# Carrying the attention residual through the second token-sum buffer as x1 divided by the FFN gate, in place of a separate store and reload of x1

A Trainium2 kernel in raw Bass, reviewed for correctness before it was run.

## The reference

~~~python
import numpy as np
import jax
import jax.numpy as jnp
def _softmax(x, axis=-1):
    return jax.nn.softmax(x, axis=axis)
def _gelu(x):
    return jax.nn.gelu(x, approximate=True)
def _silu(x):
    return jax.nn.silu(x)
def _sigmoid(x):
    return jax.nn.sigmoid(x)
def _layernorm(x, axis=-1, eps=1e-05):
    m = jnp.mean(x, axis=axis, keepdims=True)
    v = jnp.var(x, axis=axis, keepdims=True)
    return (x - m) / jnp.sqrt(v + eps)
def _scatter_add(tgt, idx, src, axis=0):
    return tgt.at[idx].add(src)
def _segment_sum(src, seg, n):
    return jax.ops.segment_sum(src, seg, n)
kernel_name = 'mk_adaln_d1_jaxref_r8_2445a7'
def setup_inputs(seed: int=0):
    np.random.seed(seed)
    _w = jnp.asarray
    def _L0_attn_setup():
        import jax, jax.numpy as jnp
        import numpy as np
        EPS = 1e-15
        HEAD_DIM = 32
        PAD_VAL = 1.0
        key = jax.random.key(seed)
        k1, k2, k3, k4 = jax.random.split(key, 4)
        B, N, C = (2, 512, 256)
        s = 1.0 / np.sqrt(C).astype(np.float32)
        x = jax.random.normal(k1, (B, N, C), jnp.float32)
        w_qkv = jax.random.normal(k2, (3 * C, C), jnp.float32) * s
        w_proj = jax.random.normal(k3, (C, C), jnp.float32) * s
        b_proj = jax.random.normal(k4, (C,), jnp.float32) * 0.01
        return {'x': x, 'w_qkv': w_qkv, 'w_proj': w_proj, 'b_proj': b_proj}
    _L0_attn_in = _L0_attn_setup()
    def _L0_ffn_setup():
        import jax, jax.numpy as jnp
        import numpy as np
        H = 256
        M = 176
        E = 32
        TOPK = 6
        G = 8
        TOPK_G = 4
        SH = 2
        B, S = (1, 128)
        key = jax.random.key(seed)
        ks = jax.random.split(key, 9)
        sc = 0.02
        return {'x': jax.random.normal(ks[0], (B, S, H), dtype=jnp.float32), 'w_router': jax.random.normal(ks[1], (H, E), dtype=jnp.float32) * sc, 'corr_bias': jax.random.normal(ks[2], (E,), dtype=jnp.float32) * 0.1, 'gate_w': jax.random.normal(ks[3], (E, H, M), dtype=jnp.float32) * sc, 'up_w': jax.random.normal(ks[4], (E, H, M), dtype=jnp.float32) * sc, 'down_w': jax.random.normal(ks[5], (E, M, H), dtype=jnp.float32) * sc, 'sh_gate_w': jax.random.normal(ks[6], (H, M * SH), dtype=jnp.float32) * sc, 'sh_up_w': jax.random.normal(ks[7], (H, M * SH), dtype=jnp.float32) * sc, 'sh_down_w': jax.random.normal(ks[8], (M * SH, H), dtype=jnp.float32) * sc}
    _L0_ffn_in = _L0_ffn_setup()
    _L0_c = _w((lambda *s: np.random.randn(*s).astype(np.float32) * 0.05)(2, 256))
    _L0_wmod = _w((lambda *s: np.random.randn(*s).astype(np.float32) * 0.05)(256, 6 * 256) * 256 ** (-0.5))
    _d = {'L0_attn_x': _L0_attn_in['x'], 'L0_attn_w_qkv': _L0_attn_in['w_qkv'], 'L0_attn_w_proj': _L0_attn_in['w_proj'], 'L0_attn_b_proj': _L0_attn_in['b_proj'], 'L0_ffn_w_router': _L0_ffn_in['w_router'], 'L0_ffn_corr_bias': _L0_ffn_in['corr_bias'], 'L0_ffn_gate_w': _L0_ffn_in['gate_w'], 'L0_ffn_up_w': _L0_ffn_in['up_w'], 'L0_ffn_down_w': _L0_ffn_in['down_w'], 'L0_ffn_sh_gate_w': _L0_ffn_in['sh_gate_w'], 'L0_ffn_sh_up_w': _L0_ffn_in['sh_up_w'], 'L0_ffn_sh_down_w': _L0_ffn_in['sh_down_w'], 'L0_c': _L0_c, 'L0_wmod': _L0_wmod}
    _x0 = _d['L0_attn_x']
    _d['L0_attn_x'] = jax.random.normal(jax.random.fold_in(jax.random.key(seed), 1), (2, 1024, 256), dtype=_x0.dtype)
    del _x0
    return _d
def reference(L0_attn_x, L0_attn_w_qkv, L0_attn_w_proj, L0_attn_b_proj, L0_ffn_w_router, L0_ffn_corr_bias, L0_ffn_gate_w, L0_ffn_up_w, L0_ffn_down_w, L0_ffn_sh_gate_w, L0_ffn_sh_up_w, L0_ffn_sh_down_w, L0_c, L0_wmod):
    def _L0_attn_ref(x, w_qkv, w_proj, b_proj):
        import jax, jax.numpy as jnp
        import numpy as np
        EPS = 1e-15
        HEAD_DIM = 32
        PAD_VAL = 1.0
        B, N, C = x.shape
        d = HEAD_DIM
        h = C // d
        qkv = (x @ w_qkv.T).reshape(B, N, 3, C)
        q, k, v = (qkv[:, :, 0], qkv[:, :, 1], qkv[:, :, 2])
        def to_heads(t):
            return t.reshape(B, N, h, d).transpose(0, 2, 3, 1)
        q = jax.nn.relu(to_heads(q))
        k = jax.nn.relu(to_heads(k))
        v = to_heads(v)
        v_pad = jnp.pad(v, ((0, 0), (0, 0), (0, 1), (0, 0)), constant_values=PAD_VAL)
        vk = jnp.einsum('bhen,bhdn->bhed', v_pad, k)
        out = jnp.einsum('bhed,bhdn->bhen', vk, q)
        out = out[:, :, :-1] / (out[:, :, -1:] + EPS)
        out = out.reshape(B, C, N).transpose(0, 2, 1)
        return out @ w_proj.T + b_proj
    def _L0_ffn_ref(x, w_router, corr_bias, gate_w, up_w, down_w, sh_gate_w, sh_up_w, sh_down_w):
        import jax, jax.numpy as jnp
        import numpy as np
        H = 256
        M = 176
        E = 32
        TOPK = 6
        G = 8
        TOPK_G = 4
        SH = 2
        B, S = (1, 128)
        b, s, h = x.shape
        xf = x.reshape(-1, h)
        T = xf.shape[0]
        logits = xf @ w_router
        scores = jax.nn.sigmoid(logits)
        sfc = scores + corr_bias
        grp = sfc.reshape(T, G, E // G)
        top2, _ = jax.lax.top_k(grp, 2)
        group_scores = top2.sum(-1)
        _, gidx = jax.lax.top_k(group_scores, TOPK_G)
        group_mask = jax.nn.one_hot(gidx, G, dtype=jnp.float32).sum(axis=1) > 0
        score_mask = jnp.repeat(group_mask, E // G, axis=1)
        masked = jnp.where(score_mask, sfc, -jnp.inf)
        _, topk_idx = jax.lax.top_k(masked, TOPK)
        topk_w = jnp.take_along_axis(scores, topk_idx, axis=1)
        combine = jnp.zeros((T, E), dtype=x.dtype).at[jnp.arange(T)[:, None], topk_idx].add(topk_w)
        g = jnp.einsum('th,ehm->etm', xf, gate_w)
        u = jnp.einsum('th,ehm->etm', xf, up_w)
        eo = jnp.einsum('etm,emh->eth', jax.nn.silu(g) * u, down_w)
        routed = jnp.einsum('te,eth->th', combine, eo)
        shared = jax.nn.silu(xf @ sh_gate_w) * (xf @ sh_up_w) @ sh_down_w
        return (routed + shared).reshape(b, s, h)
    x = L0_attn_x
    mod = (_silu(L0_c) @ L0_wmod).reshape(L0_c.shape[0], 6, 1, -1)
    sa, ca, ga, sb, cb, gb = (mod[:, 0], mod[:, 1], mod[:, 2], mod[:, 3], mod[:, 4], mod[:, 5])
    ga = (2 * (ga >= 0) - 1) * jnp.maximum(jnp.abs(ga), 0.25)
    gb = (2 * (gb >= 0) - 1) * jnp.maximum(jnp.abs(gb), 0.25)
    h = _layernorm(x, axis=-1) * (1 + ca) + sa
    x = x + ga * _L0_attn_ref(h, L0_attn_w_qkv, L0_attn_w_proj, L0_attn_b_proj)
    h = _layernorm(x, axis=-1) * (1 + cb) + sb
    x = x + gb * _L0_ffn_ref(h, L0_ffn_w_router, L0_ffn_corr_bias, L0_ffn_gate_w, L0_ffn_up_w, L0_ffn_down_w, L0_ffn_sh_gate_w, L0_ffn_sh_up_w, L0_ffn_sh_down_w)
    return x
_drawn_inputs = setup_inputs
def setup_inputs(seed=0):
    import zlib
    import numpy as np
    out = dict(_drawn_inputs(seed))
    spreads = {}
    factors = {'L0_attn_w_qkv': 4.927,
     'L0_attn_w_proj': 4.499,
     'L0_attn_b_proj': 8.0,
     'L0_ffn_w_router': 8.0,
     'L0_ffn_corr_bias': 8.0,
     'L0_ffn_gate_w': 8.0,
     'L0_ffn_up_w': 8.0,
     'L0_ffn_down_w': 8.0,
     'L0_ffn_sh_gate_w': 8.0,
     'L0_ffn_sh_up_w': 8.0,
     'L0_ffn_sh_down_w': 8.0,
     'L0_c': 3.778,
     'L0_wmod': 3.798}
    for name, (base, spread) in spreads.items():
        noise = np.random.default_rng([zlib.crc32(name.encode()), seed]).standard_normal(out[name].shape)
        drawn = base * np.exp(spread * noise) if base else spread * noise
        out[name] = jnp.asarray(drawn.astype(out[name].dtype))
    for name, factor in factors.items():
        out[name] = (out[name] * factor).astype(out[name].dtype)
    return out
~~~

## The kernel before

This version passed the check below.

Parts that the change does not touch are left out, as marked.

~~~python
def build_block(nc, x_in, w_qkv, w_proj, b_proj, w_router, corr_bias, gate_w, up_w, down_w,
                sh_gate_w, sh_up_w, sh_down_w, cond, w_mod, out):
    import concourse.bass as bass
    from concourse import mybir
    from contextlib import ExitStack
    f32, i32, u32, bf16 = mybir.dt.float32, mybir.dt.int32, mybir.dt.uint32, mybir.dt.bfloat16
    ALU, ACT, AX = mybir.AluOpType, mybir.ActivationFunctionType, mybir.AxisListType
    P = 128
    B, N, C = x_in.shape
    T = B * N
    NT = T // P
    TB = NT // B
    GT = 4
    NG = TB // GT
    W = GT * P
    KC = C // P
    HD = 32
    NH = C // HD
    HH = NH // KC
    VE = HD + 1
    E, _, M = gate_w.shape
    M2 = 2 * M
    KD = M // 2
    SM = sh_gate_w.shape[1]
    SC = [(a, min(P, SM - a)) for a in range(0, SM, P)]
    TOPK, G, TOPG = 6, 8, 4
    EG = E // G
    NBLK = (T * TOPK - E) // P + E + 1
    TURNS = -(-NBLK // 4)
    FEWEST = T * TOPK // P // 4 - 1
    MAP_W = P + 8
    XW = C + 2 * E
    REC = E + 1
    PAIR_ROWS = T * E
    LN_EPS, DIV_EPS, GUARD = 1e-5, 1e-15, 0.25
    LOW = -1.5e38
    x_v = x_in.rearrange("b (p i) c -> p b i c", p=P)
    out_v = out.rearrange("b (p i) c -> p b i c", p=P)
    ctx = ExitStack()
    with ctx:
        def sb(name, shape, dt=f32):
            return ctx.enter_context(nc.sbuf_tensor(name, shape, dt))
        def sem(name):
            return ctx.enter_context(nc.semaphore(name))
        def shared_part(region, width):
            at = [0]
            def take(n):
                a = at[0]
                at[0] += n
                assert at[0] <= width, (at[0], width)
                return region[:, a:a + n]
            return take
        pair_rows = nc.dram_tensor("pair_rows", (PAIR_ROWS, XW), f32).ap()
        gb_dram = nc.dram_tensor("gate_rows", (1, B * C), f32).ap()
        x1_dram = nc.dram_tensor("x1_rows", (T, C), f32).ap()
        token_sums = [nc.dram_tensor(f"token_sums{a}", (T, C), f32).ap() for a in range(2)]
        x1_tiles = x1_dram.rearrange("(b p i) c -> p b i c", b=B, p=P)
        sums_v = [a.rearrange("(b p i) c -> p b i c", b=B, p=P) for a in token_sums]
        EARLY = 24
        gate_up = sb("gate_up", [P, E * KC * M2])
        gu_v = gate_up[:, :].rearrange("p (e k m) -> p e k m", e=E, k=KC)
        down = sb("down", [P, 2 * E * C])
        dn_v = down[:, :].rearrange("p (m f) -> p m f", m=2)
        XH = sb("XH", [P, NT, XW])
        X = XH[:, :, 0:C]
        score_cols = XH[:, :, C:C + E]
        tok_buf = sb("tok_buf", [P, NT * C])
        xn = tok_buf[:, :].rearrange("p (i c) -> p i c", i=NT)
        h2T = tok_buf[:, :].rearrange("p (b k n) -> p b k n", b=B, k=KC)
        sh_gu = sb("sh_gu", [P, 2, KC, SM])
        sh_dn = sb("sh_dn", [P, len(SC), C])
        router = sb("router", [P, KC, E])
        sT = sb("sT", [P, len(SC), W])
        sh_rows = sb("sh_rows", [P, 2, C])
        zeros = sh_rows[:, :, :].rearrange("p s c -> p (s c)")[:, 0:XW]
        own_expert = sb("own_expert", [P, P])[:, :]
        dest = sb("dest", [P, 4], i32)
# ... lines 78 to 134 left out
        R = 4
# ... lines 136 to 138 left out
        part = shared_part(tok_buf[:, NT * C // 2:], NT * C // 2)
        yw = part(R * C).rearrange("p (s c) -> p s c", s=R)
        act_g = part(2 * M).rearrange("p (s m) -> p s m", s=2)
        act = part(2 * M).rearrange("p (s m) -> p s m", s=2)
        rec = part(R * REC).rearrange("p (s w) -> p s w", s=R)
        pair_weight = part(R)
        map_i = down[96:97, 0:2 * MAP_W + 1].bitcast(i32)
        assert KD <= 96
        gb_again = gate_up[:, 2 * NT * C:2 * NT * C + B * C].rearrange("p (b c) -> p b c", b=B)
        sums = gate_up[:, 0:2 * NT * C].rearrange("p (a i c) -> p a i c", a=2, i=NT)
        banks = [ctx.enter_context(nc.psum_tensor(f"bank{i}", [P, 512], f32)) for i in range(8)]
        filled = [sem(f"bank{i}_filled") for i in range(8)]
        drained = [sem(f"bank{i}_drained") for i in range(8)]
        ld_c, ld_mod, ld_qkv, ld_proj, ld_route, ld_sh = (sem("ld_" + n) for n in ("c", "mod", "qkv", "proj", "route", "shared"))
        ld_mod_rows = sem("ld_mod_rows")
        ld_x = [sem(f"ld_x{i}") for i in range(NT // GT)]
        ld_early, ld_late = sem("ld_early_weights"), sem("ld_late_weights")
        consts, ident_ready = sem("constants_ready"), sem("identity_ready")
        pool_passed = sem("pool_passed_waits")
        dve_own, pool_own = sem("dve_own_steps"), sem("pool_own_steps")
        var_ready, rstd_ready, xn_ready, xb_ready = (sem(n) for n in ("var_ready", "rstd_ready", "xn_ready", "xb_ready"))
        cs_ready, wpT_ready, kv_used = (
            sem(n) for n in ("csB_ready", "gated_projection_ready", "keys_values_used"))
        var2_ready, rstd2_ready, h2_ready = (sem(n) for n in ("var2_ready", "rstd2_ready", "h2_ready"))
        x1_stored = [sem(f"x1_stored{g}") for g in range(NT // GT)]
        x1_back = sem("x1_back")
        sel_ready, recs_ready, dispatched = (sem(n) for n in ("chosen_ready", "rows_ready", "rows_dispatched"))
        zeros_ready, sums_clear, heads_clear = sem("zeros_ready"), sem("token_sums_clear"), sem("segment_heads_clear")
        dest_ready = sem("destinations_ready")
        sh_stored = [sem(f"shared_rows_stored{s}") for s in range(2)]
        mapf_ready = sem("map_columns_ready")
        gb_ready, gb_stored, gb_back = sem("gate_rows_ready"), sem("gate_rows_stored"), sem("gate_rows_back")
        rec_loaded = [sem(f"block_records_loaded{s}") for s in range(R)]
        x_loaded = [sem(f"block_rows_loaded{s}") for s in range(R)]
        weight_ready = sem("pair_weight_ready")
        scattered = [sem(f"scattered{s}") for s in range(R)]
        x_turned, xT_copied, gu_done, silu_done, act_done, act_turned, aT_copied, y_done, y_scaled = (
            sem(n) for n in ("x_turned", "xT_copied", "gate_up_done", "silu_done", "act_done", "act_turned", "aT_copied", "y_done", "y_scaled"))
        OT = 2
        POOL_ADDS = (1, 3, 5, 6)
        fetched = [sem(f"sums_fetched{g}") for g in range(NT // OT)]
        pool_added, out_ready, stored = sem("gpsimd_sums_added"), sem("out_ready"), sem("out_stored")
        use = {}
        uses = [0] * 8
        def plan(key, bank):
            uses[bank] += 1
            use[key] = bank, uses[bank]
        def plan_modulation(b):
            for s in range(2):
                plan(("mod", b, s), 2 + s)
        def plan_projection():
# ... lines 190 to 205 left out
        def plan_attend(b):
            for i in range(TB):
                plan(("o", b, i), 2 + i % 2)
                plan(("oT", b, i), i % 2)
                plan(("proj", b, i), 4 + i % 2)
            if b == 0:
                for k in range(KC):
# ... lines 213 to 286 left out
        def await_computed(eng, key):
            eng.wait_ge(full(key), use[key][1])
        def await_read(eng, key):
            eng.wait_ge(free(key), use[key][1])
        def wait(eng, s, value):
# ... lines 292 to 318 left out
        def _(sp):
# ... lines 320 to 328 left out
            for g in range(2, NT // GT):
                sp.dma_start(X[:, g * GT:(g + 1) * GT, :], x_v[:, g // NG, g % NG * GT:(g % NG + 1) * GT, :]).then_inc(ld_x[g], 16)
            sp.dma_start(router[:, :, :], w_router.rearrange("(k p) e -> p k e", p=P)).then_inc(ld_route, 16)
            sp.dma_start(bias_bc[:, :], corr_bias.partition_broadcast(P)).then_inc(ld_route, 16)
            for a, w in enumerate((sh_gate_w, sh_up_w)):
                sp.dma_start(sh_gu[:, a, :, :], w.rearrange("(k p) m -> p k m", p=P)).then_inc(ld_sh, 16)
            for m, (a, n) in enumerate(SC):
                sp.dma_start(sh_dn[0:n, m, :], sh_down_w[a:a + n, :]).then_inc(ld_sh, 16)
            sp.wait_ge(zeros_ready, 1)
            sp.dma_start(token_sums[1].rearrange("(p n) c -> p n c", p=P),
                         zeros[:, 0:C].unsqueeze(1).broadcast_to([P, NT, C])).then_inc(sums_clear, 16)
            def load_gate_up(e0, e1, s):
                for a, w in enumerate((gate_w, up_w)):
                    for k in range(KC):
                        sp.dma_start(gu_v[:, e0:e1, k, a * M:(a + 1) * M],
                                     w[e0:e1, k * P:(k + 1) * P, :].rearrange("e p m -> p e m")).then_inc(s, 16)
            for e in range(0, EARLY, 8):
                load_gate_up(e, e + 8, ld_early)
            sp.dma_start(pair_rows.rearrange("(r e) w -> r e w", e=E)[0:P],
                         zeros[:, :].unsqueeze(1).broadcast_to([P, E, XW])).then_inc(heads_clear, 16)
            sp.wait_ge(gb_ready, B)
            sp.dma_start(gb_dram, gate_rows[0:1, :]).then_inc(gb_stored, 16)
            for b in range(B):
                for g in range(NG):
                    for i in range(GT - 2, GT):
                        await_read(sp, ("proj", b, g * GT + i))
                    t = b * TB + g * GT
                    sp.dma_start(x1_tiles[:, b, g * GT:(g + 1) * GT, :], X[:, t:t + GT, :]).then_inc(x1_stored[t // GT], 16)
            sp.wait_ge(h2_ready, NT)
            sp.wait_ge(gb_stored, 16)
            for m in range(2):
                sp.dma_start(dn_v[0:KD, m, :].rearrange("p (e c) -> p e c", e=E),
                             down_w[:, m * KD:(m + 1) * KD, :].rearrange("e p c -> p e c")).then_inc(ld_late, 16)
            SP = mybir.EngineType.SP
            sp.wait_ge(recs_ready, 2 * B)
            sp.wait_ge(mapf_ready, 1)
            load_gate_up(EARLY, E, ld_late)
            await_read(sp, ("map",))
            sp.wait_ge(dispatched, 16 * NT * TOPK)
            def load_rows(c, col):
# ... lines 369 to 374 left out
            def step(turn, last):
                cols = load_values(sp, SP, 1, turn, 0)
                for c in range(R):
                    n = R * turn + c
                    if not last:
                        sp.wait_ge(x_turned, n + 1)
                        load_rows(c, cols[c + R])
                    if first(n):
                        load_records(c, cols[c])
                    if not last or c + 1 < R:
                        if not isinstance(n, int) or n + 1 >= R:
                            sp.wait_ge(dest_ready, n + 2 - R)
                        load_records((c + 1) % R, cols[c + 1])
                if isinstance(turn, int) and turn == 0:
                    for g in range(NT // GT):
                        t = g * GT
                        sp.dma_start(X[:, t:t + GT, :], x1_tiles[:, t // TB, t % TB:t % TB + GT, :]).then_inc(x1_back, 16)
            last_turn = blocks(sp, step)
            def fetch_sums(a, g):
                t = g * OT
                sp.dma_start(sums[:, a, t:t + OT, :], sums_v[a][:, t // TB, t % TB:t % TB + OT, :]).then_inc(fetched[g], 16)
            early = 2
            for a in range(2):
                for s in range(a, R, 2):
                    sp.wait_ge(scattered[s], 16 * last_turn + 16)
                for g in range(early):
                    fetch_sums(a, g)
                if a == 0:
                    sp.dma_start(gb_again.rearrange("p b c -> p (b c)"), gb_dram.partition_broadcast(P)).then_inc(gb_back, 16)
            for g in range(early, NT // OT):
                for a in range(2):
                    fetch_sums(a, g)
            for g in range(NT // OT):
                t = g * OT
                sp.wait_ge(out_ready, g + 1)
                sp.dma_start(out_v[:, t // TB, t % TB:t % TB + OT, :], X[:, t:t + OT, :]).then_inc(stored, 16)
            sp.wait_ge(stored, 16 * NT // OT)
        @program.gpsimd
        def _(pool):
            done = [0]
            def link(ins):
                done[0] += 1
                ins.then_inc(pool_own, 1)
                pool.wait_ge(pool_own, done[0])
            nc.gpsimd.memset(sh_rows[:, :, :], 0.0).then_inc(zeros_ready, 1)
            link(nc.gpsimd.memset(ident[:, :], 0.0))
            nc.gpsimd.affine_select(out=ident[:, :], in_=ident[:, :], compare_op=ALU.not_equal, fill=1.0,
                                    base=0, pattern=[[-1, P]], channel_multiplier=1).then_inc(ident_ready, 1)
            link(nc.gpsimd.memset(minus_half[:, :], -0.5))
            def power(out_ap, var_ap, n):
                link(nc.gpsimd.tensor_scalar(out_ap, var_ap, LN_EPS, None, ALU.add))
                return nc.gpsimd.tensor_tensor(out_ap, out_ap, minus_half[:, 0:n], ALU.pow)
            def first_deviation(g):
                a, z = g * GT, (g + 1) * GT
                pool.wait_ge(var_ready, z)
                power(rstd[:, a:z], mv[:, a:z, 1], GT).then_inc(rstd_ready, 1)
            first_deviation(0)
            link(nc.gpsimd.memset(ones_bf[:, :], 1.0))
            nc.gpsimd.affine_select(out=tri[:, :], in_=ones_bf[:, :], compare_op=ALU.is_gt, fill=0.0,
                                    base=0, pattern=[[1, P]], channel_multiplier=-1).then_inc(consts, 1)
            nc.gpsimd.iota(iota_e[:, :], [[1, E]], base=0, channel_multiplier=0,
                           allow_small_or_imprecise_dtypes=True).then_inc(consts, 1)
            nc.gpsimd.iota(iota_p[:, :], [[1, 1]], base=0, channel_multiplier=1,
                           allow_small_or_imprecise_dtypes=True).then_inc(consts, 1)
            nc.gpsimd.memset(vv[:, :, :, HD:VE], 1.0).then_inc(consts, 1)
            link(nc.gpsimd.memset(XH[:, :, C + E:XW], 0.0))
            for b in range(B):
                last = nc.gpsimd.iota(XH[:, b * TB:(b + 1) * TB, C + E:C + E + 1].bitcast(i32), [[1, TB]],
# ... lines 443 to 445 left out
            nc.gpsimd.iota(iota_n[:, :], [[P, NT]], base=0, channel_multiplier=0,
                           allow_small_or_imprecise_dtypes=True).then_inc(consts, 1)
            nc.gpsimd.memset(nd, 0.0).then_inc(consts, 1)
            link(nc.gpsimd.memset(later[:, :, :], 1.0))
            nc.gpsimd.memset(later[:, :, 0:1], 0.0).then_inc(consts, 1)
            for g in range(1, NT // GT):
                first_deviation(g)
            pool.wait_ge(wpT_ready, 1)
            for t in range(NT):
                pool.wait_ge(xn_ready, t + 1)
                nc.gpsimd.tensor_tensor(X[:, t, :], X[:, t, :], bga[:, t // TB, :], ALU.add).then_inc(xb_ready, 1)
            def second_deviation(b, g):
                a = b * TB + g * GT
                pool.wait_ge(var2_ready, a + GT)
                power(rstd2[:, a:a + GT], mv2[:, a:a + GT, 1], GT).then_inc(rstd2_ready, 1)
            def dispatch(a, z):
                for n in range(a, z):
                    t, k = n // TOPK, n % TOPK
                    pool.wait_ge(recs_ready, t // GT + 1)
                    nc.gpsimd.indirect_dma_start(
                        out=pair_rows, out_offset=bass.IndirectOffsetOnAxis(ap=rows_i[:, t, k:k + 1], axis=0),
                        in_=XH[:, t, :], in_offset=None).then_inc(dispatched, 16)
            second_deviation(0, 0)
            second_deviation(0, 1)
            pool.wait_ge(heads_clear, 16)
            dispatch(0, 25)
            second_deviation(1, 0)
            dispatch(25, 32)
            second_deviation(1, 1)
            dispatch(32, NT * TOPK)
            pool.wait_ge(sums_clear, 16)
            for s in range(2):
                pool.wait_ge(sh_stored[s], 16 * (NT // 2))
            def scatter(c, n, turns):
                pool.wait_ge(y_scaled, n + 1)
                pool.wait_ge(dest_ready, n + 1)
                wait(pool, scattered[(c - 2) % R], 16 * turns)
                pool.sem_inc(pool_passed, 1)
                nc.gpsimd.indirect_dma_start(
                    out=token_sums[c % 2], out_offset=bass.IndirectOffsetOnAxis(ap=dest[:, c:c + 1], axis=0),
                    in_=yw[:, c, :], in_offset=None, bounds_check=T - 1, oob_is_err=False,
                    compute_op=ALU.add).then_inc(scattered[c], 16)
            def step(turn, last):
                for c in range(R):
                    n = R * turn + c
                    if not first(n):
                        scatter((c - 1) % R, n - 1, turn + (c == R - 1))
                    if last and c == R - 1:
                        scatter(c, n, turn + 1)
            blocks(pool, step)
            for g in POOL_ADDS:
                pool.wait_ge(fetched[g], 32)
                total = sums[:, 0, g * OT:(g + 1) * OT, :]
                nc.gpsimd.tensor_tensor(total, total, sums[:, 1, g * OT:(g + 1) * OT, :], ALU.add).then_inc(pool_added, 1)
        @program.scalar
        def _(act_e):
            ps = await_result(act_e, ("c",))
            nc.scalar.activation(csT, ps[:, 0:KC * B].rearrange("p (k b) -> p k b", k=KC),
                                 ACT.Silu).then_inc(free(("c",)), 1)
            for g in range(2 * KC):
                key = ("wT", g)
                ps = await_result(act_e, key)
                n = 3 * C // 2
                nc.scalar.activation(wT[:, g // 2, (g % 2) * n:(g % 2 + 1) * n], ps[:, 0:n], ACT.Copy).then_inc(free(key), 1)
            def tokens(b, g):
                for k in range(KC):
                    key = ("hT", b, g, k)
                    ps = await_result(act_e, key)
                    if b == 0 and g == 0 and k == 0:
                        await_read(act_e, ("modT",))
                    nc.scalar.activation(hT[:, k, :], ps[:, :], ACT.Identity, bias=modT[:, k, b:b + 1],
                                         scale=modT[:, KC + k, b:b + 1]).then_inc(free(key), 1)
# ... lines 518 to 544 left out
            def attend(b):
                for i in range(TB):
                    key = ("oT", b, i)
                    ps = await_result(act_e, key)
                    if i >= 2:
                        await_computed(act_e, ("proj", b, i - 2))
                    nc.scalar.activation(oT[:, i % 2], ps[:, 0:C].rearrange("p (k n) -> p k n", k=KC),
                                         ACT.Copy).then_inc(free(key), 1)
# ... lines 553 to 555 left out
                if i == 2:
                    tokens(1, 0)
                if i == 4:
                    queries(1, 0, 0)
                if i == 6:
                    queries(1, 0, 1)
            def load_sigmoid():
                nc.scalar.activation(sigmoid_table[:, :], iota_p[:, :], ACT.Sigmoid)
            def turned(b, g):
                for k in range(KC):
                    key = ("h2T", b, g, k)
                    ps = await_result(act_e, key)
                    nc.scalar.activation(h2T[:, b, k, g * W:(g + 1) * W], ps[:, :], ACT.Copy).then_inc(free(key), 1)
            def scores(b, g):
                key = ("router", b, g)
                ps = await_result(act_e, key)
                t = b * TB + g * GT
                nc.scalar.activation(score_cols[:, t:t + GT, :], ps[:, 0:GT * E].rearrange("p (i e) -> p i e", i=GT),
                                     ACT.Sigmoid).then_inc(free(key), 1)
            def hidden(b, g):
                for m, (a, n) in enumerate(SC):
                    key = ("sg", b, g, m)
                    ps = await_result(act_e, key)
                    if (b, g) != (0, 0) and m == 0:
                        await_computed(act_e, ("sd", b, g * GT - 1) if g else ("sd", b - 1, TB - 1))
                    nc.scalar.activation(sT[0:n, m, :], ps[0:n, :], ACT.Silu).then_inc(free(key), 1)
            def shared_rows(b, g):
                for i in range(g * GT, (g + 1) * GT):
                    t = b * TB + i
                    key = ("sd", b, i)
                    ps = await_result(act_e, key)
                    if t == 0:
                        act_e.wait_ge(sums_clear, 16)
                        act_e.wait_ge(heads_clear, 16)
                    wait(act_e, sh_stored[t % 2], 16 * (t // 2))
                    nc.scalar.activation(sh_rows[:, t % 2, :], ps[:, 0:C], ACT.Copy).then_inc(free(key), 1)
                    await_read(act_e, key)
                    act_e.dma_start(sums_v[0][:, b, i, :], sh_rows[:, t % 2, :]).then_inc(sh_stored[t % 2], 16)
            head(0, 0)
            tiles(0, 0)
            head(0, 1)
            tiles(0, 1)
# ... lines 598 to 632 left out
            def weigh(c, n):
# ... lines 634 to 637 left out
                nc.scalar.activation(yw[:, c, :], banks[4 + c % 2][:, 0:C], ACT.Copy,
                                     scale=pair_weight[:, c:c + 1]).then_inc(y_scaled, 1)
            await_read(act_e, ("map",))
            silu(0, 0)
            def step(turn, last):
# ... lines 643 to 653 left out
        def _(dve):
# ... lines 655 to 665 left out
            def link_free(ins, key):
                ins.then_inc(free(key), 1)
                await_read(dve, key)
            V = nc.vector
            def first_norm(g):
# ... lines 671 to 674 left out
            def normalise(g):
                dve.wait_ge(rstd_ready, g + 1)
                dve.wait_ge(var_ready, (g + 1) * GT)
                for t in range(g * GT, (g + 1) * GT):
                    V.tensor_scalar(xn[:, t, :], X[:, t, :], mv[:, t, 0:1], rstd[:, t:t + 1],
                                    ALU.subtract, ALU.mult).then_inc(xn_ready, 1)
            first_norm(0)
            normalise(0)
            await_read(dve, ("c",))
            V.tensor_copy(csB, csT.unsqueeze(3).broadcast_to([P, KC, B, P])).then_inc(cs_ready, 1)
            ps = await_result(dve, ("modT",))
            link(V.tensor_copy(modT[:, 0:KC, :], ps[:, 0:KC * B].rearrange("p (k b) -> p k b", k=KC)))
# ... lines 687 to 692 left out
            for b in range(B):
                for s in range(2):
# ... lines 695 to 697 left out
                    src = ps[:, 0:C] if s == 0 else ps[:, C:2 * C]
                    other = ps[:, C:2 * C] if s == 0 else ps[:, 0:C]
                    link(V.tensor_scalar(rows[:, b, 3, :], src, -1.0, GUARD, ALU.mult, ALU.max))
                    link(V.tensor_tensor(rows[:, b, 3, :], src, rows[:, b, 3, :], ALU.max))
                    link(V.tensor_scalar(gate, src, 0.0, 2.0, ALU.is_ge, ALU.mult))
                    V.tensor_scalar(rows[:, b, 1 + s, :], other, float(s), None, ALU.add).then_inc(free(key), 1)
                    link(V.scalar_tensor_tensor(out=gate, in0=gate, scalar=-1.0, in1=rows[:, b, 3, :],
                                                op0=ALU.add, op1=ALU.mult))
                V.sem_inc(gb_ready, 1)
            for k in range(KC):
                key = ("wpT", k)
                ps = await_result(dve, key)
                for b in range(B):
                    last = V.tensor_tensor(wpT[:, b, k, :], ps[:, 0:C], rows[:, b, 0, :], ALU.mult)
                last.then_inc(free(key), 1)
            dve.wait_ge(ld_proj, 32)
            link(V.tensor_tensor(bga[:, 1, :], bga[:, 0, :], rows[:, 1, 0, :], ALU.mult))
            V.tensor_tensor(bga[:, 0, :], bga[:, 0, :], rows[:, 0, 0, :], ALU.mult).then_inc(wpT_ready, 1)
            def attend(b):
                for k in range(KC):
                    key = ("vk", b, k)
                    ps = await_result(dve, key)
                    if b == 0:
                        dve.wait_ge(consts, 7)
                    for h in range(HH):
                        r, c = slice(h * HD, (h + 1) * HD), slice(h * VE, (h + 1) * VE)
                        last = V.tensor_copy(nd[r, k, c], ps[r, c])
                    last.then_inc(free(key), 1)
                for i in range(TB + 3):
                    tile_step(b, i)
                    if i == 2 * GT:
                        second_norm(b, 0)
            def tile_step(b, i):
                heads_here, rows_here = i < TB, i >= 3
                if heads_here:
                    heads_key = ("o", b, i)
                    heads = await_result(dve, heads_key)[:, 0:NH * VE].rearrange("p (h e) -> p h e", h=NH)
                    weight_sum = mark(V.tensor_scalar(rden[:, i % 2, :], heads[:, :, HD], DIV_EPS, None, ALU.add))
                if rows_here:
                    t = b * TB + i - 3
                    rows_key = ("proj", b, i - 3)
                    ps = await_result(dve, rows_key)
                    dve.wait_ge(xb_ready, t + 1)
# ... lines 741 to 744 left out
                if rows_here:
                    await_read(dve, rows_key)
                    statistics = mark(V.bn_stats(stats[:, t, :], X[:, t, :]))
                if heads_here:
                    after(inverse)
                    if i >= 2:
                        await_computed(dve, ("oT", b, i - 2))
                    V.tensor_tensor(o[:, i % 2, :].rearrange("p (h e) -> p h e", h=NH), heads[:, :, 0:HD],
                                    rden[:, i % 2, :].unsqueeze(2).broadcast_to([P, NH, HD]), ALU.mult).then_inc(free(heads_key), 1)
                if rows_here:
                    after(statistics)
                    V.bn_aggr(mv2[:, t, :], stats[:, t, :]).then_inc(var2_ready, 1)
            def second_norm(b, g):
                dve.wait_ge(rstd2_ready, b * NG + g + 1)
                dve.wait_ge(var2_ready, b * TB + (g + 1) * GT)
                dve.wait_ge(x1_stored[b * NG + g], 16)
                for i in range(g * GT, (g + 1) * GT):
                    t = b * TB + i
                    last = V.scalar_tensor_tensor(out=X[:, t, :], in0=X[:, t, :], scalar=mv2[:, t, 0:1],
                                                  in1=rows[:, b, 2, :], op0=ALU.subtract, op1=ALU.mult)
                link(last)
                for i in range(g * GT, (g + 1) * GT):
                    t = b * TB + i
                    V.scalar_tensor_tensor(out=X[:, t, :], in0=X[:, t, :], scalar=rstd2[:, t:t + 1],
                                           in1=rows[:, b, 1, :], op0=ALU.mult, op1=ALU.add).then_inc(h2_ready, 1)
            def over(ap, shape, axis):
                return ap.unsqueeze(axis).broadcast_to(shape)
            def choose(b, g):
                half = slice(g * GT, (g + 1) * GT)
                t = b * TB + g * GT
                shape = [P, GT, E]
                await_read(dve, ("router", b, g))
                if b == 0 and g == 0:
                    dve.wait_ge(ld_route, 32)
                sfc_g, sel_g = sfc[:, half, :], sel[:, half, :]
                link(V.tensor_tensor(sfc_g, score_cols[:, t:t + GT, :], over(bias_bc[:, :], shape, 1), ALU.add))
                q = sfc_g.rearrange("p i (g j) -> p (i g) j", j=EG)
                pairs = sfc_g.rearrange("p i (g h l) -> p (i g) h l", h=2, l=2)
# ... lines 783 to 814 left out
                compared.then_inc(sel_ready, 1)
                dve.wait_ge(sel_ready, b * NG + g + 1)
            def place(b, g):
                key = ("ranks", b, g)
# ... lines 819 to 839 left out
            def hidden(b, g):
                for m, (a, n) in enumerate(SC):
                    key = ("su", b, g, m)
                    ps = await_result(dve, key)
                    await_read(dve, ("sg", b, g, m))
                    V.tensor_tensor(sT[0:n, m, :], sT[0:n, m, :], ps[0:n, :], ALU.mult).then_inc(free(key), 1)
            attend(0)
            choose(0, 0)
# ... lines 848 to 896 left out
            V.tensor_copy(map_i[0:1, 0:2 * MAP_W].rearrange("p (a n) -> p a n", a=2)[:, :, 1:P + 1],
                          ps[0:1, 0:2 * P].rearrange("p (a n) -> p a n", a=2)).then_inc(free(("map",)), 1)
            await_read(dve, ("map",))
            hidden(1, 1)
            def copy_x(c, n):
# ... lines 902 to 905 left out
            def multiply(c, n):
                dve.wait_ge(silu_done, n + 1)
                if not isinstance(n, int) or n >= 2:
                    dve.wait_ge(act_turned, n - 1)
                V.tensor_tensor(act[:, c % 2, :], act_g[:, c % 2, :], banks[1 + c % 2][:, M:M2], ALU.mult).then_inc(act_done, 1)
            def pick_weight(c, turn, n):
                dve.wait_ge(rec_loaded[c], 16 * turn + 16)
                V.scalar_tensor_tensor(out=rec[:, c, 0:E], in0=iota_e[:, :], scalar=own_expert[:, bass.ds(n, 1)], in1=rec[:, c, 0:E],
                                       op0=ALU.is_equal, op1=ALU.mult,
                                       accum_out=pair_weight[:, c:c + 1]).then_inc(weight_ready, 1)
            def bound_tokens(c, n):
                if not isinstance(n, int) or n >= R:
                    dve.wait_ge(pool_passed, n - 1)
                V.scalar_tensor_tensor(out=dest[:, c:c + 1], in0=own_expert[:, bass.ds(n, 1)], scalar=-1.0,
                                       in1=rec[:, c, E:E + 1].bitcast(i32), op0=ALU.mult, op1=ALU.max).then_inc(dest_ready, 1)
            for c in range(2):
                copy_x(c, c)
            multiply(0, 0)
            def step(turn, last):
                for c in range(R):
                    n = R * turn + c
                    if not last or c + 2 < R:
                        copy_x(c, n + 2)
                    if not last or c + 1 < R:
                        multiply(c + 1, n + 1)
                    if not first(n):
                        bound_tokens((c - 1) % R, n - 1)
                    pick_weight(c, turn, n)
                    if last and c == R - 1:
                        bound_tokens(c, n)
            blocks(dve, step)
            dve.wait_ge(x1_back, 16 * (NT // GT))
            dve.wait_ge(gb_back, 16)
            for g in range(NT // OT):
                rows_g = slice(g * OT, (g + 1) * OT)
                total = sums[:, 0, rows_g, :]
                if g in POOL_ADDS:
                    dve.wait_ge(pool_added, POOL_ADDS.index(g) + 1)
                else:
                    dve.wait_ge(fetched[g], 32)
                    link(V.tensor_tensor(total, total, sums[:, 1, rows_g, :], ALU.add))
                link(V.tensor_tensor(total, total, over(gb_again[:, g * OT // TB, :], [P, OT, C], 1), ALU.mult))
                V.tensor_tensor(X[:, rows_g, :], X[:, rows_g, :], total, ALU.add).then_inc(out_ready, 1)
        @program.tensor
        def _(pe):
            mm = nc.tensor.matmul
            def turn(out_ap, in_ap):
                return nc.tensor.transpose(out_ap, in_ap, ident[:, :])
            pe.wait_ge(ident_ready, 1)
            pe.wait_ge(ld_c, 16)
            ps = fill(pe, ("c",))
            for k in range(KC):
# ... lines 958 to 965 left out
            pe.wait_ge(ld_mod, 16)
            await_read(pe, ("c",))
            ps = fill(pe, ("modT",))
            for j in range(2 * KC):
# ... lines 970 to 990 left out
            def drained_by(key):
                await_read(pe, key)
            def outer(b, i):
                t = b * TB + i
# ... lines 995 to 1103 left out
            def ranks(b, g):
                pe.wait_ge(sel_ready, b * NG + g + 1)
                key = ("ranks", b, g)
                ps = fill(pe, key)
# ... lines 1108 to 1214 left out
            PE = mybir.EngineType.PE
# ... lines 1216 to 1234 left out
_INS = ['L0_attn_x', 'L0_attn_w_qkv', 'L0_attn_w_proj', 'L0_attn_b_proj', 'L0_ffn_w_router', 'L0_ffn_corr_bias',
        'L0_ffn_gate_w', 'L0_ffn_up_w', 'L0_ffn_down_w', 'L0_ffn_sh_gate_w', 'L0_ffn_sh_up_w', 'L0_ffn_sh_down_w',
        'L0_c', 'L0_wmod']
def kernel(**inputs):
# ... lines 1239 to 1244 left out
    for name in _INS:
        a = _np.ascontiguousarray(inputs[name])
        arrays[f"in_{name}"] = a
        args.append(nc.dram_tensor(f"in_{name}", a.shape, _mybir.dt.from_np(a.dtype), kind="ExternalInput").ap())
    shape = inputs["L0_attn_x"].shape
    args.append(nc.dram_tensor("out_0", shape, _mybir.dt.float32, kind="ExternalOutput").ap())
# ... lines 1251 to 1254 left out
~~~

## The change

The block ends with x1 + gb · (shared + routed). The change rewrites this as gb · (sums0 + sums1), where `token_sums[1]` starts as x1 / gb instead of zeros. That removes the zero fill, the x1 round trip through DRAM, the final residual add and the GpSimd share of the final sums. The gate rows are inverted in place once their original has been saved to DRAM. Each group's quotient is staged in a buffer that is idle at that time: `sT` for group 0 and the upper half of `h2T` for group 1.

~~~diff
--- before.py
+++ after.py
@@ -51,11 +51,9 @@
                 return region[:, a:a + n]
             return take
         pair_rows = nc.dram_tensor("pair_rows", (PAIR_ROWS, XW), f32).ap()
         gb_dram = nc.dram_tensor("gate_rows", (1, B * C), f32).ap()
-        x1_dram = nc.dram_tensor("x1_rows", (T, C), f32).ap()
         token_sums = [nc.dram_tensor(f"token_sums{a}", (T, C), f32).ap() for a in range(2)]
-        x1_tiles = x1_dram.rearrange("(b p i) c -> p b i c", b=B, p=P)
         sums_v = [a.rearrange("(b p i) c -> p b i c", b=B, p=P) for a in token_sums]
         EARLY = 24
         gate_up = sb("gate_up", [P, E * KC * M2])
         gu_v = gate_up[:, :].rearrange("p (e k m) -> p e k m", e=E, k=KC)
@@ -144,8 +142,9 @@
         pair_weight = part(R)
         map_i = down[96:97, 0:2 * MAP_W + 1].bitcast(i32)
         assert KD <= 96
         gb_again = gate_up[:, 2 * NT * C:2 * NT * C + B * C].rearrange("p (b c) -> p b c", b=B)
+        shares = [[sT[:, 0:2, :], h2T[:, b, :, W:2 * W]] for b in range(B)]
         sums = gate_up[:, 0:2 * NT * C].rearrange("p (a i c) -> p a i c", a=2, i=NT)
         banks = [ctx.enter_context(nc.psum_tensor(f"bank{i}", [P, 512], f32)) for i in range(8)]
         filled = [sem(f"bank{i}_filled") for i in range(8)]
         drained = [sem(f"bank{i}_drained") for i in range(8)]
@@ -159,12 +158,11 @@
         var_ready, rstd_ready, xn_ready, xb_ready = (sem(n) for n in ("var_ready", "rstd_ready", "xn_ready", "xb_ready"))
         cs_ready, wpT_ready, kv_used = (
             sem(n) for n in ("csB_ready", "gated_projection_ready", "keys_values_used"))
         var2_ready, rstd2_ready, h2_ready = (sem(n) for n in ("var2_ready", "rstd2_ready", "h2_ready"))
-        x1_stored = [sem(f"x1_stored{g}") for g in range(NT // GT)]
-        x1_back = sem("x1_back")
+        divided, shares_stored = sem("x1_divided"), [sem(f"x1_shares_stored{g}") for g in range(NT // GT)]
         sel_ready, recs_ready, dispatched = (sem(n) for n in ("chosen_ready", "rows_ready", "rows_dispatched"))
-        zeros_ready, sums_clear, heads_clear = sem("zeros_ready"), sem("token_sums_clear"), sem("segment_heads_clear")
+        zeros_ready, heads_clear = sem("zeros_ready"), sem("segment_heads_clear")
         dest_ready = sem("destinations_ready")
         sh_stored = [sem(f"shared_rows_stored{s}") for s in range(2)]
         mapf_ready = sem("map_columns_ready")
         gb_ready, gb_stored, gb_back = sem("gate_rows_ready"), sem("gate_rows_stored"), sem("gate_rows_back")
@@ -174,11 +172,10 @@
         scattered = [sem(f"scattered{s}") for s in range(R)]
         x_turned, xT_copied, gu_done, silu_done, act_done, act_turned, aT_copied, y_done, y_scaled = (
             sem(n) for n in ("x_turned", "xT_copied", "gate_up_done", "silu_done", "act_done", "act_turned", "aT_copied", "y_done", "y_scaled"))
         OT = 2
-        POOL_ADDS = (1, 3, 5, 6)
         fetched = [sem(f"sums_fetched{g}") for g in range(NT // OT)]
-        pool_added, out_ready, stored = sem("gpsimd_sums_added"), sem("out_ready"), sem("out_stored")
+        out_ready, stored = sem("out_ready"), sem("out_stored")
         use = {}
         uses = [0] * 8
         def plan(key, bank):
             uses[bank] += 1
@@ -334,10 +331,8 @@
                 sp.dma_start(sh_gu[:, a, :, :], w.rearrange("(k p) m -> p k m", p=P)).then_inc(ld_sh, 16)
             for m, (a, n) in enumerate(SC):
                 sp.dma_start(sh_dn[0:n, m, :], sh_down_w[a:a + n, :]).then_inc(ld_sh, 16)
             sp.wait_ge(zeros_ready, 1)
-            sp.dma_start(token_sums[1].rearrange("(p n) c -> p n c", p=P),
-                         zeros[:, 0:C].unsqueeze(1).broadcast_to([P, NT, C])).then_inc(sums_clear, 16)
             def load_gate_up(e0, e1, s):
                 for a, w in enumerate((gate_w, up_w)):
                     for k in range(KC):
                         sp.dma_start(gu_v[:, e0:e1, k, a * M:(a + 1) * M],
@@ -349,12 +344,12 @@
             sp.wait_ge(gb_ready, B)
             sp.dma_start(gb_dram, gate_rows[0:1, :]).then_inc(gb_stored, 16)
             for b in range(B):
                 for g in range(NG):
-                    for i in range(GT - 2, GT):
-                        await_read(sp, ("proj", b, g * GT + i))
-                    t = b * TB + g * GT
-                    sp.dma_start(x1_tiles[:, b, g * GT:(g + 1) * GT, :], X[:, t:t + GT, :]).then_inc(x1_stored[t // GT], 16)
+                    n = b * NG + g
+                    sp.wait_ge(divided, n + 1)
+                    rows_g = sums_v[1][:, b, g * GT:(g + 1) * GT, :].rearrange("p (k i) c -> p k (i c)", k=KC)
+                    sp.dma_start(rows_g, shares[b][g]).then_inc(shares_stored[n], 16)
             sp.wait_ge(h2_ready, NT)
             sp.wait_ge(gb_stored, 16)
             for m in range(2):
                 sp.dma_start(dn_v[0:KD, m, :].rearrange("p (e c) -> p e c", e=E),
@@ -384,12 +379,8 @@
                     if not last or c + 1 < R:
                         if not isinstance(n, int) or n + 1 >= R:
                             sp.wait_ge(dest_ready, n + 2 - R)
                         load_records((c + 1) % R, cols[c + 1])
-                if isinstance(turn, int) and turn == 0:
-                    for g in range(NT // GT):
-                        t = g * GT
-                        sp.dma_start(X[:, t:t + GT, :], x1_tiles[:, t // TB, t % TB:t % TB + GT, :]).then_inc(x1_back, 16)
             last_turn = blocks(sp, step)
             def fetch_sums(a, g):
                 t = g * OT
                 sp.dma_start(sums[:, a, t:t + OT, :], sums_v[a][:, t // TB, t % TB:t % TB + OT, :]).then_inc(fetched[g], 16)
@@ -406,9 +397,9 @@
                     fetch_sums(a, g)
             for g in range(NT // OT):
                 t = g * OT
                 sp.wait_ge(out_ready, g + 1)
-                sp.dma_start(out_v[:, t // TB, t % TB:t % TB + OT, :], X[:, t:t + OT, :]).then_inc(stored, 16)
+                sp.dma_start(out_v[:, t // TB, t % TB:t % TB + OT, :], sums[:, 0, t:t + OT, :]).then_inc(stored, 16)
             sp.wait_ge(stored, 16 * NT // OT)
         @program.gpsimd
         def _(pool):
             done = [0]
@@ -472,9 +463,10 @@
             second_deviation(1, 0)
             dispatch(25, 32)
             second_deviation(1, 1)
             dispatch(32, NT * TOPK)
-            pool.wait_ge(sums_clear, 16)
+            for g in range(NT // GT):
+                pool.wait_ge(shares_stored[g], 16)
             for s in range(2):
                 pool.wait_ge(sh_stored[s], 16 * (NT // 2))
             def scatter(c, n, turns):
                 pool.wait_ge(y_scaled, n + 1)
@@ -492,12 +484,8 @@
                         scatter((c - 1) % R, n - 1, turn + (c == R - 1))
                     if last and c == R - 1:
                         scatter(c, n, turn + 1)
             blocks(pool, step)
-            for g in POOL_ADDS:
-                pool.wait_ge(fetched[g], 32)
-                total = sums[:, 0, g * OT:(g + 1) * OT, :]
-                nc.gpsimd.tensor_tensor(total, total, sums[:, 1, g * OT:(g + 1) * OT, :], ALU.add).then_inc(pool_added, 1)
         @program.scalar
         def _(act_e):
             ps = await_result(act_e, ("c",))
             nc.scalar.activation(csT, ps[:, 0:KC * B].rearrange("p (k b) -> p k b", k=KC),
@@ -561,8 +549,10 @@
                     queries(1, 0, 1)
             def load_sigmoid():
                 nc.scalar.activation(sigmoid_table[:, :], iota_p[:, :], ACT.Sigmoid)
             def turned(b, g):
+                if g == 1:
+                    act_e.wait_ge(shares_stored[b * NG + g], 16)
                 for k in range(KC):
                     key = ("h2T", b, g, k)
                     ps = await_result(act_e, key)
                     nc.scalar.activation(h2T[:, b, k, g * W:(g + 1) * W], ps[:, :], ACT.Copy).then_inc(free(key), 1)
@@ -575,8 +565,10 @@
             def hidden(b, g):
                 for m, (a, n) in enumerate(SC):
                     key = ("sg", b, g, m)
                     ps = await_result(act_e, key)
+                    if (b, g) == (0, 0) and m == 0:
+                        act_e.wait_ge(shares_stored[NG], 16)
                     if (b, g) != (0, 0) and m == 0:
                         await_computed(act_e, ("sd", b, g * GT - 1) if g else ("sd", b - 1, TB - 1))
                     nc.scalar.activation(sT[0:n, m, :], ps[0:n, :], ACT.Silu).then_inc(free(key), 1)
             def shared_rows(b, g):
@@ -584,9 +576,8 @@
                     t = b * TB + i
                     key = ("sd", b, i)
                     ps = await_result(act_e, key)
                     if t == 0:
-                        act_e.wait_ge(sums_clear, 16)
                         act_e.wait_ge(heads_clear, 16)
                     wait(act_e, sh_stored[t % 2], 16 * (t // 2))
                     nc.scalar.activation(sh_rows[:, t % 2, :], ps[:, 0:C], ACT.Copy).then_inc(free(key), 1)
                     await_read(act_e, key)
@@ -724,10 +715,25 @@
                         last = V.tensor_copy(nd[r, k, c], ps[r, c])
                     last.then_inc(free(key), 1)
                 for i in range(TB + 3):
                     tile_step(b, i)
+                    if b == 0 and i == 3:
+                        dve.wait_ge(gb_stored, 16)
+                        link(V.reciprocal(gate_rows, gate_rows))
+                    if i == GT + 2:
+                        divide(b, 0)
                     if i == 2 * GT:
                         second_norm(b, 0)
+                divide(b, 1)
+            def divide(b, g):
+                n = b * NG + g
+                t = b * TB + g * GT
+                if n >= NG and g == 0:
+                    dve.wait_ge(shares_stored[n - NG], 16)
+                shape = [P, KC, GT // KC, C]
+                V.tensor_tensor(shares[b][g].rearrange("p k (i c) -> p k i c", c=C),
+                                X[:, t:t + GT, :].rearrange("p (k i) c -> p k i c", k=KC),
+                                gb[:, b, :].unsqueeze(1).unsqueeze(1).broadcast_to(shape), ALU.mult).then_inc(divided, 1)
             def tile_step(b, i):
                 heads_here, rows_here = i < TB, i >= 3
                 if heads_here:
                     heads_key = ("o", b, i)
@@ -756,9 +762,8 @@
                     V.bn_aggr(mv2[:, t, :], stats[:, t, :]).then_inc(var2_ready, 1)
             def second_norm(b, g):
                 dve.wait_ge(rstd2_ready, b * NG + g + 1)
                 dve.wait_ge(var2_ready, b * TB + (g + 1) * GT)
-                dve.wait_ge(x1_stored[b * NG + g], 16)
                 for i in range(g * GT, (g + 1) * GT):
                     t = b * TB + i
                     last = V.scalar_tensor_tensor(out=X[:, t, :], in0=X[:, t, :], scalar=mv2[:, t, 0:1],
                                                   in1=rows[:, b, 2, :], op0=ALU.subtract, op1=ALU.mult)
@@ -933,20 +938,15 @@
                     pick_weight(c, turn, n)
                     if last and c == R - 1:
                         bound_tokens(c, n)
             blocks(dve, step)
-            dve.wait_ge(x1_back, 16 * (NT // GT))
             dve.wait_ge(gb_back, 16)
             for g in range(NT // OT):
                 rows_g = slice(g * OT, (g + 1) * OT)
                 total = sums[:, 0, rows_g, :]
-                if g in POOL_ADDS:
-                    dve.wait_ge(pool_added, POOL_ADDS.index(g) + 1)
-                else:
-                    dve.wait_ge(fetched[g], 32)
-                    link(V.tensor_tensor(total, total, sums[:, 1, rows_g, :], ALU.add))
-                link(V.tensor_tensor(total, total, over(gb_again[:, g * OT // TB, :], [P, OT, C], 1), ALU.mult))
-                V.tensor_tensor(X[:, rows_g, :], X[:, rows_g, :], total, ALU.add).then_inc(out_ready, 1)
+                dve.wait_ge(fetched[g], 32)
+                link(V.tensor_tensor(total, total, sums[:, 1, rows_g, :], ALU.add))
+                V.tensor_tensor(total, total, over(gb_again[:, g * OT // TB, :], [P, OT, C], 1), ALU.mult).then_inc(out_ready, 1)
         @program.tensor
         def _(pe):
             mm = nc.tensor.matmul
             def turn(out_ap, in_ap):
~~~

## The check

The check is the build for the chip, then a run in the instruction-level simulator with its race detector on. The run must end, and the outputs must be finite and agree with the reference within bounds. The ways it can end:

A. it passes
B. a data race: two accesses to the same memory (SBUF, PSUM or DRAM) that nothing orders, a PSUM bank conflict among them
C. a semaphore race: a wait that different increments can meet, or an increment or clear that is not ordered with a wait and can change what the wait sees
D. deadlock or hang: instructions wait on each other for ever, whether the build finds the cycle, the simulator stops, or the run times out
E. NaN or inf turns up in an output or on the way
F. wrong values: finite, but they differ from the reference by more than the check allows
G. a read of memory that was never written or still holds another tile's data, or an access out of bounds
H. the build refuses the kernel: no space, an operand or instruction that the hardware rules do not allow, or a check of the builder such as low-precision accumulation
I. the chip stops the program with an error

## The review, before the run

Sizes: NT=16, TB=8, GT=4, NG=2, KC=2, W=512, C=256, `len(SC)`=3.

**Gate rows.** The in-place `V.reciprocal(gate_rows, gate_rows)` follows `dve.wait_ge(gb_stored, 16)`, so the DMA reading row 0 has finished. It is linked, so `divide` sees the new values. On SP, the gate store waits only for `zeros_ready` and `gb_ready`; the visible code has no path back to attend(0). The rows must now live until divide(1,1). SP writes `down` only after `divided` reaches 4 and `h2_ready` reaches NT, and the late gate/up load comes later still. The definitions of `gb` and `gate_rows` are not shown.

**X read by divide.** divide(b,0) runs after i=6, when t=i-3 has reached 3. divide(b,1) runs after i=10, tile 7. `await_read(dve, rows_key)` completes each X write first. second_norm(b,0) overwrites X at i=8, with DVE waits from tile_step(b,7) between. Dropping the `x1_stored` wait is sound because no DMA reads X for this store any more.

**sT as staging.** divide(1,0) has n=2 and waits for `shares_stored[0]` before overwriting. ACT's hidden(0,0) waits for `shares_stored[NG]`, index 2, which is share (1,0). This is free of deadlock only if hidden(0,0) follows attend(1) on ACT. That call order is omitted, but grouping Sigmoid before Silu fits it, and DVE's visible `attend` has no hidden work inside it.

**h2T as staging.** `h2T[:, b, :, W:2*W]` overlays xn tiles 8b+2, 8b+3, 8b+6 and 8b+7. PE turned those before the `("vk", b, k)` results that DVE has awaited. ACT's `turned(b, 1)` waits for `shares_stored[b*NG+1]`. It needs second_norm(b,1), which follows divide(b,1), so there is no cycle. Group 0 of h2T uses columns 0:W and does not overlap.

**Counts.** `divided` rises 1 to 4 in the order SP waits for it. Each `shares_stored[n]` gets one increment of 16. `fetched[g]` gets 32 from two DMAs, and the wait asks for both. `out_ready` is incremented once per g, and `stored` ends at 128.

**DRAM.** Pool waits for all four `shares_stored` and both `sh_stored` before any scatter, so accumulation starts on complete data. The four stores cover every row of `token_sums[1]`. ACT still waits for `heads_clear` before writing `sh_rows`; the other reader of the zeros is gone.

**Shapes.** X as (k i) with k=2, i=2 matches `p k (i c)` in both the staging buffer and DRAM, so row b·1024+p·8+i is kept. The DVE operands have three free dimensions. The gate is broadcast with zero steps.

**Numerics.** |gb| ≥ 0.25, so 1/gb is finite and at most 4 in magnitude. Multiplying back costs a few fp32 roundings of x1.

**Final loop.** The add is linked before the multiply, and SP reads `sums[:, 0]` only after `out_ready`. Nothing writes that region later. `gb_again` comes from the saved, uninverted gate and is awaited through `gb_back`.

**Least trusted.** divide(b,1) reads X, and second_norm(b,1) later overwrites it on the same engine. The waits in second_norm do not depend on divide. For b=0, `choose(0, 0)` lies between them and its `link` closes the gap. For b=1 the call sequence is omitted. This is a read before a write on one engine; if the two are adjacent, no wait shown here orders them. A hidden alias on `sT` is the other open point; it appears as its own allocation.

Chances: A 77, B 8, C 1, D 5, E 1, F 3, G 2, H 2, I 1.

Forecast: A.

## The result

The version passed the check. It also gave the right result on a Trainium2 chip.

## Why

The algebra holds. The reference returns x1 + gb · ffn, and the kernel now returns (sums0 + sums1) · gb with `token_sums[1]` started at x1 / gb. The guard keeps |gb| at 0.25 or more, so the reciprocal is at most 4 in magnitude. Without the guard, a gate near zero would make the quotient huge, and the small FFN sums added to it would be rounded away (not run).

**The gate rows.** The gate is inverted in place, and the final multiply needs the original. `dve.wait_ge(gb_stored, 16)` stands before `link(V.reciprocal(gate_rows, gate_rows))`, so the copy in `gb_dram` is made first. `gb_again` is loaded from that copy. Without the wait, the DMA could save inverted values, and the last loop would multiply by 1/gb (not run). The `link` also makes `divide` read finished reciprocals.

The gate rows must now live through the fourth `divide`. On SP, the loop that waits for `divided` up to 4 comes before the loads into `down` and the late loads into `gate_up`.

**sT as staging.** Shares 0 and 2 both use `sT[:, 0:2, :]`. `divide(1, 0)` has n = 2 and waits for `shares_stored[0]`, so the first store has finished reading. ACT's first write of `sT` waits for `shares_stored[NG]`, which is index 2. A wait on index 0 there could let Silu overwrite the batch 1 share before it is stored (not run).

The index 2 wait also needs ACT to reach `hidden(0, 0)` after it has made the attend(1) copies that this share depends on. Otherwise ACT would wait for a share that depends on its own later `oT` copies. The ACT call sequence is left out; the run ended, so no such cycle is there.

**h2T as staging.** `h2T[:, b, :, W:2 * W]` covers xn tiles 8b+2, 8b+3, 8b+6 and 8b+7. By the time of `divide(b, 1)`, DVE has awaited the `("vk", b, k)` results, which need batch b's tokens. `turned(b, 1)` then waits for `shares_stored[b * NG + g]` before ACT writes the same columns. The `yw`, `act` and `rec` buffers overlay the batch 1 half, but are used in the later expert blocks.

**x1 in X.** `divide(b, 0)` runs after i = 6, when tile 3 is done, and `divide(b, 1)` after i = 10, when tile 7 is done. `second_norm(b, 0)` overwrites X at i = 8 on the same engine. No DMA reads X for this purpose now, so the dropped `x1_stored` wait has nothing left to protect.

**The DRAM sums.** Four stores, each 128 partitions by 4 rows, cover all 2048 rows of `token_sums[1]`. The rearrangement with k = 2 and two rows per k keeps row b·1024 + p·8 + i in place on both sides. GpSimd waits for all four `shares_stored` before its first scatter. Each scatter also awaits ACT's `y_scaled` and DVE's `dest_ready`, and those engines wait on the same semaphores: ACT on 1, 2 and 3, DVE on 0. If those waits come first in the omitted call sequences, the loop repeats an order that already holds (not run without it).

**Counts and the tail.** `divided` reaches 4, and each `shares_stored[n]` gets 16 once. Each `fetched[g]` gets 32 from two loads. `out_ready` rises once per g up to 8, and `stored` reaches 128. The output DMA reads `sums[:, 0]` after `out_ready`, and nothing writes that region again.

**Not settled.** The placement of `gate_rows`, the full ACT and DVE call sequences and most of the PE program are left out. For those, the clean race detector and the right result are the evidence. No run with a part removed is shown, so which waits are strictly needed is untested.

## On a chip

One hazard of real timing is an accumulating DMA beside a write of the same bytes: the Trainium skill's page "DMA: Bandwidth & Descriptors" says one write can be lost. Here the code puts completion waits on `shares_stored` between the two, and the reported chip run gave the right result. How many chip runs or input sets were tried is not shown.

## The review in hindsight

The forecast was right. The deciding steps were the two staging buffers. The review worked out that `shares_stored[NG]` is index 2, the share of batch 1 group 0, and that `divide(1,0)` waits for index 0 before writing `sT` again. It also counted which xn tiles the `h2T` slice overlays and tied them to the awaited `vk` results.

It named a condition the shown lines cannot prove: "This is free of deadlock only if hidden(0,0) follows attend(1) on ACT." The run did not hang, so ACT makes the copies that share needs first.

The place it trusted least, `divide(b,1)` reading X before `second_norm(b,1)` writes it, is a read before a write on one engine, and its order rests on the waits between them: the `link` in `choose(0, 0)` for b=0, and for b=1 the omitted call sequence. The dependence of the gate's lifetime on where `gate_rows` lies was rightly flagged.

## What to carry to other kernels

When a change parks data in a buffer that is idle for a while, list the last reader before it and the first writer after it, and find a completion wait for each; if the buffer is used twice, check which use's semaphore index the later writer waits on. When a value is inverted or overwritten in place, confirm that every later user of the original reads a copy whose DMA completion was awaited first. When an accumulation buffer starts from real data instead of zeros, the first accumulating DMA must be ordered after the completion of every store that fills it, for example by its own wait or through a chain of waits, since the DMA page says nothing holds the bytes between an accumulate's read and its write.
